# A change to a kernel

A Trainium2 kernel in raw Bass. Each change is traced through the code before it is run; then its result is given, and at the end why.

## The inputs

From the reference program:

~~~python
kernel_name = 'mk_seq_preln_d2_jaxref_r8_26b24a'
~~~

The reference program's inputs, by name, type and shape:

~~~text
L0_attn_x: float32 [2, 1024, 128]
L0_attn_ln_scale: float32 [128]
L0_attn_ln_bias: float32 [128]
L0_attn_Wq: float32 [128, 1024]
L0_attn_Wkv: float32 [128, 512]
L0_attn_qn_scale: float32 [64]
L0_attn_qn_bias: float32 [64]
L0_attn_kn_scale: float32 [64]
L0_attn_kn_bias: float32 [64]
L0_attn_Wout: float32 [1024, 128]
L0_ffn_W1: float32 [8, 128, 512]
L0_ffn_b1: float32 [8, 512]
L0_ffn_W2: float32 [8, 512, 128]
L0_ffn_b2: float32 [8, 128]
L0_ffn_Wr: float32 [128, 8]
L0_ffn_br: float32 [8]
L0_ffn_gamma: float32 [128]
L0_ffn_beta: float32 [128]
L1_attn_key_in: float32 [256, 4, 128]
L1_attn_value_in: float32 [256, 4, 128]
L1_attn_ln_g: float32 [128]
L1_attn_ln_b: float32 [128]
L1_attn_Wu: float32 [256, 128]
L1_attn_bu: float32 [256]
L1_attn_Wv: float32 [256, 128]
L1_attn_bv: float32 [256]
L1_attn_Wb: float32 [128, 128]
L1_attn_bb: float32 [128]
L1_attn_qqw: float32 [128]
L1_attn_qqb: float32 [128]
L1_attn_qkw: float32 [128]
L1_attn_qkb: float32 [128]
L1_attn_lqw: float32 [128]
L1_attn_lqb: float32 [128]
L1_attn_lkw: float32 [128]
L1_attn_lkb: float32 [128]
L1_attn_Wo: float32 [128, 256]
L1_attn_bo: float32 [128]
L1_attn_w_rel: float32 [127]
L1_ffn_w_gate: int32 [384, 128]
L1_ffn_w_up: int32 [384, 128]
L1_ffn_w_down: int32 [128, 384]
~~~

## The kernel

This version passes the check below. Parts that the changes do not touch are left out, as marked.

~~~python
from contextlib import ExitStack
import numpy as np
import concourse.bass as bass
from concourse import mybir
F32 = mybir.dt.float32
F32R = mybir.dt.float32r
I32 = mybir.dt.int32
U32 = mybir.dt.uint32
ALU = mybir.AluOpType
ACT = mybir.ActivationFunctionType
AX_X = mybir.AxisListType.X
P = 128
BATCH, SEQ, DIM = 2, 1024, 128
TILES = SEQ // P
HEADS, GROUPS, DH = 16, 4, 64
INNER, KV = HEADS * DH, GROUPS * DH
# ... lines 17 to 20 left out
EH, S = 256, 128
UVB = 2 * EH + S
CHUNK = 64
HID1 = 384
HT = HID1 // P
SCALE1 = 1.0 / 127.0
LN_EPS, ATT_EPS = 1e-5, 1e-6
TURNED = HEADS // 2 + GROUPS
UNITS = 4
BLOCKS = HEADS // 2 * TILES // 2
BODY = 4
BODIES = BLOCKS // BODY
# ... lines 33 to 38 stand in the diff
CHUNKS = BATCH * TILES // T
PAIRED = [0, 2, 1, 3]
LNS = 4 * CHUNKS
W_UVB, W_O, W_GATE, W_UP, W_DOWN, W_TILES = 0, 5, 7, 10, 13, 16
def column(v):
    return v.rearrange("(p a) -> p a", a=1)
def row(v):
    return v.rearrange("(a n) -> a n", a=1)
def everywhere(v, parts=P):
    return v.partition_broadcast(parts)
def over_last(t, n):
    return t.unsqueeze(2).broadcast_to([t.shape[0], t.shape[1], n])
def over_mid(t, m):
    return t.unsqueeze(1).broadcast_to([t.shape[0], m, t.shape[1]])
def build(nc, a, turn, out):
    with ExitStack() as ctx:
        def sb(name, shape, dt=F32, where=ctx):
            return where.enter_context(nc.sbuf_tensor(name, shape, dt))
        def sem(name):
            return ctx.enter_context(nc.semaphore(name))
        psum = ctx.enter_context(nc.psum_tensor("psum", [P, 4096], F32))
        x = sb("x", [P, BATCH, TILES, DIM])
        xv = [a["L0_attn_x"][b].rearrange("(p j) d -> p j d", j=TILES) for b in range(BATCH)]
        ident = sb("ident", [P, P])
        wt = sb("wt", [P, W_TILES * P])
        gamma = sb("gamma", [P, DIM])
        beta = sb("beta", [P, DIM])
# ... lines 66 to 76 left out
        first_layer(nc, a, xv, x, ident, wt, psum, sb, sem, shared)
        rest(nc, a, x, ident, wt, psum, sb, sem, out, shared, turn)
def first_layer(nc, a, xv, x, ident, wt, psum, sb, sem, c):
    with ExitStack() as own:
        def mine(name, shape, dt=F32):
            return sb(name, shape, dt, own)
        wqkv = mine("wqkv", [P, QKV])
        wmean = mine("wmean", [P, NORMED])
        wout = mine("wout", [P, HEADS // 2, DIM])
# ... lines 86 to 92 left out
        qh = mine("qh", [P, HEADS // 2, SEQ], F32R)
        ql = mine("ql", [P, HEADS // 2, SEQ], F32R)
        kh = mine("kh", [P, GROUPS, SEQ], F32R)
        kl = mine("kl", [P, GROUPS, SEQ], F32R)
        vb = mine("vb", [P, GROUPS, TILES, DH])
        qs = [mine(f"qs{i}", [P, UNITS, P], F32R) for i in range(BODY)]
        qm = [mine(f"qm{i}", [P, UNITS, P], F32R) for i in range(BODY)]
        kg = mine("kg", [P, SEQ], F32R)
        kgl = mine("kgl", [P, SEQ], F32R)
        vg = mine("vg", [P, TILES, DH])
        PT = TILES * 2 * QB
        space = mine("space", [P, 12 * SEQ])
        pt = [space[:, i * PT:(i + 1) * PT].rearrange("p (k q) -> p k q", k=TILES) for i in range(2)]
        work = space[:, 2 * PT:]
        acc = [work[:, i * 2 * QB:(i + 1) * 2 * QB] for i in range(2)]
        ot = [work[:, (4 + i) * QB:(5 + i) * QB] for i in range(2)]
# ... lines 109 to 115 stand in the diff
        spaces = []
        for size in (NORMED * DH, SEQ, TURNED * P, TURNED * P, TURNED * P, NORMED * DH, NORMED * DH):
            spaces.append(space[:, at:at + size])
            at += size
        hsq = spaces[0]
        xnt = spaces[1]
        qn = spaces[2][:, 0:INNER].rearrange("p (h d) -> p h d", d=DH)
        kn = spaces[2][:, INNER:].rearrange("p (g t d) -> p g t d", t=2, d=DH)
        t1 = [t.rearrange("p (h q) -> p h q", q=P) for t in spaces[3:5]]
        qk_raw = spaces[5:7]
        cen = [space[:, (3 + i) * SEQ:(4 + i) * SEQ].rearrange("p (j d) -> p j d", d=DIM) for i in range(BATCH)]
        sq = [space[:, (5 + i) * SEQ:(6 + i) * SEQ] for i in range(BATCH)]
# ... lines 128 to 136 left out
        dve_step = sem("dve_step")
# ... lines 138 to 156 left out
        v_made = sem("v_made")
# ... lines 158 to 165 left out
        q_in = [sem(f"q_in{i}") for i in range(BODY)]
        k_in = [sem(f"k_in{i}") for i in range(4)]
        v_in = [sem(f"v_in{i}") for i in range(4)]
        scored = sem("scored")
        max_made = sem("max_made")
        max_turned = sem("max_turned")
        max_placed = sem("max_placed")
        key_scored = sem("key_scored")
        exp_made = sem("exp_made")
        pool_added = sem("pool_added")
        late_added = sem("late_added")
        pv_made = sem("pv_made")
        sums_made = sem("sums_made")
        rinv_made = sem("rinv_made")
        ot_made = sem("ot_made")
        y_made = sem("y_made")
        x_added = sem("x_added")
# ... lines 183 to 189 left out
        biases = [a["L1_attn_bu"][0:P], a["L1_attn_bu"][P:EH], a["L1_attn_bv"][0:P], a["L1_attn_bv"][P:EH], a["L1_attn_bb"]]
        small += [(c["uvb_bias"][:, e:e + 1], column(v)) for e, v in enumerate(biases)]
        small += [(c["qk_cols"][:, n:n + 1], column(a[f"L1_attn_{v}"])) for n, v in enumerate(("qqw", "qkw", "qqb", "qkb"))]
        mine_small = [(aln_s[:, :], column(a["L0_attn_ln_scale"])), (aln_b[:, :], column(a["L0_attn_ln_bias"])),
                      (wout[:, :, :], a["L0_attn_Wout"].rearrange("(h p) d -> p h d", p=P))]
        for half in range(2):
            rows = slice(half * DH, (half + 1) * DH)
# ... lines 197 to 204 stand in the diff
        def exists(beta, part, back):
            return {"first": beta >= back, "mid": True, "last": beta < back}[part]
        block = own.enter_context(nc.Block())
        @block.sync
        def _(sp):
            sp.dma_start(x[:, 0], xv[0]).then_inc(x_in[0], 16)
            sp.dma_start(x[:, 1], xv[1]).then_inc(x_in[1], 16)
# ... lines 212 to 217 left out
            with sp.Fori(0, BATCH) as b:
                def load_q(i, beta, wait=True):
                    n = BODY * i + beta
                    to = beta % BODY
                    if wait:
                        sp.wait_ge(key_scored, (b * BLOCKS + n - BODY + 1) * TILES)
                    at = bass.ds(n * QB, QB)
                    for h in range(2):
                        rows, cols = slice(h * DH, (h + 1) * DH), slice(2 * h, 2 * h + 2)
                        high = qh[rows, :, :].bitcast(F32).rearrange("p h q -> p (h q)")[:, at]
                        low = ql[rows, :, :].bitcast(F32).rearrange("p h q -> p (h q)")[:, at]
                        for dst, src in ((qs[to][0:DH, cols, :], high), (qs[to][DH:P, cols, :], low), (qm[to][0:DH, cols, :], high)):
                            sp.dma_start(dst.rearrange("p u q -> p (u q)").bitcast(F32), src).then_inc(q_in[to], 16)
                def load_k(i, quarter, wait=True):
                    if wait:
                        sp.wait_ge(key_scored, (b * BLOCKS + BODY * i - 1) * TILES + 2 * quarter + 2)
                    at = slice(quarter * QB, (quarter + 1) * QB)
                    sp.dma_start(kg[:, at].bitcast(F32), kh[:, :, at].bitcast(F32)[:, bass.ds(i // 2, 1), :].rearrange("p g k -> p (g k)")).then_inc(k_in[quarter], 16)
                    sp.dma_start(kgl[0:KR, at].bitcast(F32), kl[0:KR, :, at].bitcast(F32)[:, bass.ds(i // 2, 1), :].rearrange("p g k -> p (g k)")).then_inc(k_in[quarter], 16)
                def load_v(i, quarter, wait=True):
                    if wait:
                        sp.wait_ge(pv_made, (b * BLOCKS + BODY * i - 1) * TILES + 2 * quarter + 2)
                    at = slice(2 * quarter, 2 * quarter + 2)
                    sp.dma_start(vg[:, at, :], vb[:, i // 2, at, :]).then_inc(v_in[quarter], 16)
                def body(i, last):
# ... lines 243 to 252 stand in the diff
                for t in range(4):
                    for made in (keys_low_made, v_made):
                        sp.wait_ge(made, TILES * b + 2 * t + 2)
                    load_k(0, t, wait=False)
                    load_v(0, t, wait=False)
                    for made in (high_made, low_made):
                        sp.wait_ge(made, TILES * b + 2 * t + 2)
# ... lines 260 to 262 left out
                with sp.Fori(1, BODIES - 1) as i:
                    body(i, last=False)
                body(BODIES - 1, last=True)
        @block.gpsimd
        def _(pool):
            pool.memset(ident[:, :], 0.0).then_inc(pool_step, 1)
            pool.memset(c["ones_square"][:, :], 1.0).then_inc(pool_step, 1)
            pool.wait_ge(pool_step, 1)
            pool.affine_select(out=ident[:, :], in_=ident[:, :], compare_op=ALU.not_equal, fill=1.0, base=0,
                               pattern=[[-1, P]], channel_multiplier=1).then_inc(ident_made, 1)
            pool.wait_ge(ident_made, 1)
            pool.memset(kl[DH:KR, :, :].bitcast(F32), 1.0).then_inc(pool_step, 1)
            pool.wait_ge(pool_step, 3)
            with pool.Fori(0, BATCH) as b:
                def high(j):
                    at = slice(j * P, (j + 1) * P)
                    pool.wait_ge(t1_keys_made, TILES * b + j + 1)
                    pool.sem_inc(pool_step, 1)
                    pool.tensor_scalar(kh[:, :, at], t1[j % 2][:, HEADS // 2:, :], 1.0, 0.0, ALU.mult, ALU.add)\
                        .then_inc(keys_high_made, 1)
                    pool.wait_ge(keys_high_made, TILES * b + j + 1)
                    pool.tensor_tensor(kl[0:DH, :, at], t1[j % 2][0:DH, HEADS // 2:, :], kh[0:DH, :, at].bitcast(F32),
# ... lines 285 to 287 left out
                    pool.tensor_scalar(qh[:, :, at], t1[j % 2][:, 0:HEADS // 2, :], 1.0, 0.0, ALU.mult, ALU.add)\
                        .then_inc(high_made, 1)
                for j in range(TILES):
                    pool.wait_ge(kn_made, TILES * b + j + 1)
                    pool.sem_inc(pool_step, 1)
                    pool.tensor_scalar(kn[:, :, 1, :], kn[:, :, 0, :], 1.0, 0.0, ALU.mult, ALU.add).then_inc(twin_made, 1)
# ... lines 294 to 296 left out
                def slot(i, beta, part):
                    if not exists(beta, part, 1):
                        return
                    m = b * BLOCKS + BODY * i + beta - 1
                    par = (beta - 1) % 2
                    for kt in range(1, TILES if part != "last" else LATE):
                        pool.wait_ge(exp_made, m * TILES + kt + 1)
                        if kt == 1:
                            if exists(beta, part, 3):
                                pool.wait_ge(sums_made, m - 1)
                        else:
                            pool.wait_ge(pool_added, m * (TILES - 1) + kt - 1)
                        pool.tensor_tensor(acc[par], pt[par][:, 0, :] if kt == 1 else acc[par], pt[par][:, kt, :], ALU.add)\
                            .then_inc(pool_added, 1)
                for beta in range(BODY):
                    slot(0, beta, "first")
                with pool.Fori(1, BODIES) as i:
                    for beta in range(BODY):
                        slot(i, beta, "mid")
                slot(BODIES, 0, "last")
        @block.tensor
        def _(pe):
            pe.wait_ge(ident_made, 1)
            for b in range(BATCH):
                pe.wait_ge(xn_made, b + 1)
                for j in range(TILES):
                    last = pe.transpose(psum[:, b * SEQ + j * P:b * SEQ + (j + 1) * P], cen[b][:, j, :], ident[:, :])
# ... lines 324 to 326 left out
            for t in range(W_TILES):
                last = pe.transpose(psum[:, 2 * SEQ + t * P:2 * SEQ + (t + 1) * P], raw[:, t * P:(t + 1) * P], ident[:, :])
# ... lines 329 to 331 left out
            with pe.Fori(0, BATCH) as b:
                def project(j):
                    if j:
                        pe.wait_ge(raw_made, TILES * b + j)
                        pe.wait_ge(v_made, TILES * b + j)
# ... lines 337 to 344 left out
                pe.wait_ge(x_added, FIRST + b * BLOCKS)
                for j in range(TILES):
                    if j + 2 < TILES:
                        project(j + 2)
                    pe.wait_ge(qn_made, TILES * b + j + 1)
                    if j:
                        pe.wait_ge(t1_made, TILES * b + j)
                    pe.wait_ge(twin_made, TILES * b + j + 1)
                    for h in range(TURNED):
                        last = pe.transpose(qnt[:, h * P:(h + 1) * P], spaces[2][:, h * P:(h + 1) * P], ident[:, :])
# ... lines 355 to 398 stand in the diff
                        for h in range(2):
# ... lines 400 to 440 stand in the diff
            act.dma_start(raw[:, 0:2 * P].rearrange("p (t d) -> p t d", t=2), a["L1_attn_Wu"].rearrange("(t p) d -> p t d", p=P)).then_inc(r_in, 16)
            act.dma_start(raw[:, 2 * P:4 * P].rearrange("p (t d) -> p t d", t=2), a["L1_attn_Wv"].rearrange("(t p) d -> p t d", p=P)).then_inc(r_in, 16)
            act.dma_start(raw[:, 4 * P:5 * P], a["L1_attn_Wb"]).then_inc(r_in, 16)
            act.dma_start(raw[:, W_O * P:W_GATE * P], a["L1_attn_Wo"]).then_inc(r_in, 16)
            act.dma_start(rawi[:, 0:HID1].rearrange("p (t d) -> p t d", t=HT), a["L1_ffn_w_gate"].rearrange("(t p) d -> p t d", p=P)).then_inc(r_in, 16)
            act.dma_start(rawi[:, HID1:2 * HID1].rearrange("p (t d) -> p t d", t=HT), a["L1_ffn_w_up"].rearrange("(t p) d -> p t d", p=P)).then_inc(r_in, 16)
            act.dma_start(rawi[:, 2 * HID1:3 * HID1], a["L1_ffn_w_down"]).then_inc(r_in, 16)
# ... lines 448 to 454 left out
            for b in range(BATCH):
                act.wait_ge(xn_turned, b + 1)
                act.activation((xnt, xkeep)[b], psum[:, b * SEQ:(b + 1) * SEQ], ACT.Identity, bias=aln_b[:, 0:1], scale=aln_s[:, 0:1])\
                   .then_inc((xnt_made, keep_made)[b], 1)
            act.wait_ge(w_turned, 1)
            act.activation(wt[:, 0:SEQ], psum[:, 2 * SEQ:3 * SEQ], ACT.Copy)
            act.activation(wt[:, SEQ:2 * SEQ], psum[:, 3 * SEQ:4 * SEQ], ACT.Copy).then_inc(w_kept, 1)
            with act.Fori(0, BATCH) as b:
                def scale(j):
                    act.wait_ge(qn_turned, TILES * b + j + 1)
                    if j >= 2:
                        act.wait_ge(high_made, TILES * b + j - 1)
                        act.wait_ge(low_made, TILES * b + j - 1)
                        act.wait_ge(keys_low_made, TILES * b + j - 1)
                    act.activation(t1[j % 2][:, HEADS // 2:, :].rearrange("p h q -> p (h q)"), qnt[:, HEADS // 2 * P:], ACT.Identity,
                                   bias=qk_o[:, 1:2], scale=qk_s[:, 1:2]).then_inc(t1_keys_made, 1)
                    act.activation(t1[j % 2][:, 0:HEADS // 2, :].rearrange("p h q -> p (h q)"), qnt[:, 0:HEADS // 2 * P], ACT.Identity,
                                   bias=qk_o[:, 0:1], scale=qk_s[:, 0:1]).then_inc(t1_made, 1)
                def out_of_psum(j):
# ... lines 474 to 476 left out
                    act.activation(qk_raw[j % 2], qkv[:, 0:NORMED * DH], ACT.Copy).then_inc(raw_made, 1)
                    act.activation(vb[:, :, j, :], qkv[:, NORMED * DH:QKV].rearrange("p (g d) -> p g d", d=DH), ACT.Copy).then_inc(v_made, 1)
                out_of_psum(0)
                for j in range(TILES):
# ... lines 481 to 485 left out
                    act.activation(hst[:, 1, :], hst[:, 0, :], ACT.Sqrt, bias=eps[:, 0:1], scale=1.0 / DH).then_inc(hroot_made, 1)
                    if j:
                        scale(j - 1)
                scale(TILES - 1)
                def slot(i, beta, part):
                    if not exists(beta, part, 1):
                        return
                    m = b * BLOCKS + BODY * i + beta - 1
                    par = (beta - 1) % 2
                    for kt in range(TILES):
                        act.wait_ge(key_scored, m * TILES + kt + 1)
                        if exists(beta, part, 3):
# ... lines 498 to 504 stand in the diff
                    for beta in range(BODY):
                        slot(i, beta, "mid")
                slot(BODIES, 0, "last")
# ... lines 508 to 515 stand in the diff
                dve.tensor_reduce(st[:, b, 0, :], xb, AX_X, ALU.add).then_inc(dve_step, 1)
                dve.wait_ge(dve_step, steps + 1)
                dve.tensor_scalar(st[:, b, 0, :], st[:, b, 0, :], 1.0 / DIM, None, ALU.mult).then_inc(dve_step, 1)
                dve.wait_ge(dve_step, steps + 2)
                dve.tensor_tensor(cen[b], xb, over_last(st[:, b, 0, :], DIM), ALU.subtract).then_inc(cen_made, 1)
                steps += 2
            for b in range(BATCH):
                dve.wait_ge(sq_made, b + 1)
                dve.tensor_reduce(st[:, b, 1, :], sq[b].rearrange("p (j d) -> p j d", d=DIM), AX_X, ALU.add).then_inc(dve_step, 1)
                steps += 1
                dve.wait_ge(dve_step, steps)
                dve.tensor_scalar(st[:, b, 1, :], st[:, b, 1, :], (1.0 + ATT_EPS) / DIM, ATT_EPS * LN_EPS, ALU.mult, ALU.add).then_inc(var_made, 1)
            for b in range(BATCH):
                dve.wait_ge(root_made, b + 1)
                dve.reciprocal(st[:, b, 3, :], st[:, b, 2, :]).then_inc(dve_step, 1)
                steps += 1
                dve.wait_ge(dve_step, steps)
                dve.tensor_tensor(cen[b], cen[b], over_last(st[:, b, 3, :], DIM), ALU.mult).then_inc(xn_made, 1)
            dve.wait_ge(r_in, 16 * N_RAW)
            dve.tensor_scalar(raw[:, W_GATE * P:], rawi[:, :], SCALE1, None, ALU.mult).then_inc(w_float, 1)
            dve.wait_ge(w_in, 32)
            heads = wqkv[:, 0:NORMED * DH].rearrange("p (h d) -> p h d", d=DH)
            dve.tensor_reduce(wmean[:, :], heads, AX_X, ALU.add).then_inc(dve_step, 1)
            dve.wait_ge(dve_step, steps + 1)
            dve.tensor_scalar(wmean[:, :], wmean[:, :], 1.0 / DH, None, ALU.mult).then_inc(dve_step, 1)
            dve.wait_ge(dve_step, steps + 2)
            dve.tensor_tensor(heads, heads, over_last(wmean[:, :], DH), ALU.subtract).then_inc(w_centred, 1)
            dve.wait_ge(c_in, 16 * N_SMALL)
            dve.tensor_scalar(qk_s[:, 0:1], qk_s[:, 0:1], DH ** -0.5, None, ALU.mult).then_inc(dve_step, 1)
            dve.tensor_scalar(qk_o[:, 0:1], qk_o[:, 0:1], DH ** -0.5, None, ALU.mult).then_inc(dve_step, 1)
            dve.wait_ge(shared_in, 16 * len(small))
            dve.wait_ge(keep_made, 1)
            with dve.Fori(0, BATCH) as b:
# ... lines 549 to 552 left out
                for j in range(TILES):
                    n = TILES * b + j
                    dve.wait_ge(hsq_made, n + 1)
                    dve.tensor_reduce(hst[:, 0, :], hsq.rearrange("p (h d) -> p h d", d=DH), AX_X, ALU.add)\
                       .then_inc(hsum, 1)
                    dve.wait_ge(hroot_made, n + 1)
                    dve.reciprocal(hst[:, 2, :], hst[:, 1, :]).then_inc(hinv_made, 1)
                    dve.wait_ge(hinv_made, n + 1)
                    if j:
                        dve.wait_ge(qn_turned, n)
                    dve.wait_ge(raw_made, n + 1)
                    heads_raw = qk_raw[j % 2].rearrange("p (h d) -> p h d", d=DH)
                    dve.tensor_tensor(kn[:, :, 0, :], heads_raw[:, HEADS:, :], over_last(hst[:, 2, HEADS:], DH), ALU.mult).then_inc(kn_made, 1)
                    dve.tensor_tensor(qn, heads_raw[:, 0:HEADS, :], over_last(hst[:, 2, 0:HEADS], DH), ALU.mult).then_inc(qn_made, 1)
                    if j >= 2:
                        low(j - 2)
# ... lines 569 to 606 stand in the diff
                    slot(0, beta, "first")
                with dve.Fori(1, BODIES) as i:
# ... lines 609 to 614 stand in the diff
                for kt in range(LATE + 1, TILES):
                    dve.wait_ge(exp_made, m * TILES + kt + 1)
                    if kt > LATE + 1:
                        dve.wait_ge(late_added, b * (TILES - LATE - 2) + kt - LATE - 1)
                    if kt == TILES - 1:
# ... lines 620 to 626 stand in the diff
    with ExitStack() as own:
        def mine(name, shape, dt=F32):
            return sb(name, shape, dt, own)
        stats = mine("stats", [P, LNS, T, 6])
        mv = mine("mv", [P, LNS, T, 2])
        inv = mine("inv", [P, LNS, 2, T])
        minus = mine("minus", [P, CHUNKS, T])
        half_power = mine("half_power", [P, 2 * T])
# ... lines 635 to 667 left out
        exp_made = sem("exp2_made")
# ... lines 669 to 710 left out
        def wide(m):
            return psum[:, (m % 4) * CW:(m % 4 + 1) * CW]
        def by_token(m):
            return psum[:, (4 + m % 2) * CW:(5 + m % 2) * CW]
        def other(m):
            return psum[:, (6 + m % 2) * CW:(7 + m % 2) * CW]
        FIRST_IN = CHUNKS * UP
        FIRST_PAIR = FIRST_IN + CHUNKS * IN
        def wait_wide(pe, m):
# ... lines 720 to 724 left out
            elif m < FIRST_PAIR:
# ... lines 726 to 731 left out
        OTHER = ([("rows", n) for n in range(8)]
# ... lines 733 to 735 left out
        def wait_other(pe, m):
# ... lines 737 to 741 left out
            elif kind == "turned_q":
# ... lines 743 to 765 left out
        def _(pool):
# ... lines 767 to 769 left out
            def root(k, both=False):
                roots[0] += 1
                pool.wait_ge(var_made, roots[0])
                flat = inv[:, k, 0:2 if both else 1, :].rearrange("p s t -> p (s t)")
                pool.tensor_tensor(flat, flat, half_power[:, 0:2 * T if both else T], ALU.pow).then_inc(inv_made, 1)
            def shortcut(ch):
# ... lines 776 to 778 left out
                pool.tensor_tensor(minus[:, ch, :], mv[:, k, :, 0], inv[:, k, 0, :], ALU.mult).then_inc(pool_step, 1)
                pool.tensor_tensor(xb[:, ch, :, :], xc(ch), over_mid(bo[:, :], T), ALU.add).then_inc(pool_step, 1)
                pool.wait_ge(pool_step, 1 + 4 * ch + 2)
                pool.tensor_scalar(minus[:, ch, :], minus[:, ch, :], -1.0, 0.0, ALU.mult, ALU.add).then_inc(pool_step, 1)
                pool.wait_ge(pool_step, 1 + 4 * ch + 3)
                for t in range(T):
                    last = pool.tensor_scalar(yb[:, t, :], xc(ch)[:, t, :], inv[:, k, 0, t:t + 1], minus[:, ch, t:t + 1], ALU.mult, ALU.add)
                last.then_inc(pool_step, 1)
                pool.wait_ge(pool_step, 1 + 4 * ch + 4)
                pool.tensor_tensor(xb[:, ch, :, :], xb[:, ch, :, :], yb[:, :, :], ALU.add).then_inc(short_made, 1)
            def products(h):
# ... lines 790 to 792 left out
                for n, (l, m) in ((1, (1, 0)), (2, (1, 1))):
                    last = pool.tensor_tensor(vu[:, n, :, :], uvb[:, 2 * m + h, 2:4, :], uvb[:, 2 * l + h, 0:2, :], ALU.mult)
# ... lines 795 to 797 left out
            for ch in range(CHUNKS):
                pool.tensor_tensor(xb[:, ch, :, :], xc(ch), over_mid(beta[:, :], T), ALU.add).then_inc(beta_added, 1)
            for ch in range(CHUNKS):
                root(CHUNKS + ch)
                root(2 * CHUNKS + ch, both=True)
# ... lines 803 to 810 left out
        def _(pe):
# ... lines 812 to 816 left out
            def turn(n, ch):
                pe.wait_ge(rows_made, n + 1)
                at = next_other()
                for t in range(T):
                    last = pe.transpose(at[:, t * P:(t + 1) * P], y0[:, ch, t, :], ident[:, :])
# ... lines 822 to 939 left out
        def _(act):
            def keep(n, ch, scale=None, bias=None, total=None):
                act.wait_ge(rows_turned, n + 1)
                at = other(OTHER.index(("rows", n)))
                if scale is None:
                    act.activation(turned[:, ch, :], at, ACT.Copy, **({} if total is None else dict(accum_out=total))).then_inc(rows_kept, 1)
                else:
                    act.activation(turned[:, ch, :], at, ACT.Identity, bias=bias, scale=scale).then_inc(rows_kept, 1)
# ... lines 948 to 962 left out
            def relus(h):
                for i, n in enumerate((0, 2, 1)):
# ... lines 965 to 967 left out
                    act.activation(kern[:, n, :], other(OTHER.index(("dots", 4 * h + i + 1))), ACT.Relu, bias=c["rel"][:, n:n + 1],
                                   scale=1.0 / CHUNK).then_inc(relu_made, 1)
# ... lines 970 to 977 left out
            for b in range(BATCH):
# ... lines 979 to 981 left out
                act.activation(router[:, b, 2, :], router[:, b, 1, :], ACT.Exp, accum_out=wv[:, b, 2:3]).then_inc(exp_made, 1)
                act.wait_ge(shifted, 2 * b + 2)
                act.activation(router[:, b, 6, 0:1], router[:, b, 5, 0:1], ACT.Exp).then_inc(exp_w, 1)
# ... lines 985 to 1005 left out
        def _(dve):
            steps = [0]
            def link(ins):
                steps[0] += 1
                ins.then_inc(step, 1)
                dve.wait_ge(step, steps[0])
            def moments(k, rows, eps, outer=0.0):
# ... lines 1013 to 1018 left out
                last = dve.tensor_scalar(inv[:, k, 0, :], mv[:, k, :, 1], eps, None, ALU.add)
                if outer:
                    last = dve.tensor_scalar(inv[:, k, 1, :], mv[:, k, :, 1], 1.0 + outer, outer * eps, ALU.mult, ALU.add)
                last.then_inc(var_made, 1)
            def normalise(k, rows, ch, which=0):
                dve.wait_ge(inv_made, k + 1)
                for t in range(T):
                    last = dve.tensor_scalar(y0[:, ch, t, :], rows[:, t, :], mv[:, k, t, 0:1], inv[:, k, which, t:t + 1], ALU.subtract, ALU.mult)
                last.then_inc(rows_made, 1)
            def route(b):
                r = router[:, b, :, :]
                dve.wait_ge(logits_made, b + 1)
                link(dve.scalar_tensor_tensor(out=r[:, 0, :], in0=by_token(b)[0:1, 0:EXPERTS], scalar=1.0 / SEQ, in1=br[:, :],
                                              op0=ALU.mult, op1=ALU.add))
                link(dve.tensor_reduce(wv[:, b, 3:4], r[:, 0, :], AX_X, ALU.max))
                dve.tensor_scalar(r[:, 1, :], r[:, 0, :], wv[:, b, 3:4], None, ALU.subtract).then_inc(shifted, 1)
                dve.wait_ge(exp_made, b + 1)
                link(dve.reciprocal(wv[:, b, 2:3], wv[:, b, 2:3]))
                link(dve.tensor_scalar(r[:, 3, :], r[:, 2, :], wv[:, b, 2:3], None, ALU.mult))
# ... lines 1038 to 1041 left out
                link(dve.tensor_scalar(r[:, 6, 1:2], r[:, 6, 0:1], 1.0, None, ALU.add))
                link(dve.reciprocal(wv[:, b, 0:1], r[:, 6, 1:2]))
                dve.tensor_tensor(wv[:, b, 1:2], wv[:, b, 0:1], r[:, 6, 0:1], ALU.mult).then_inc(wv_made, 1)
            def weigh(b):
# ... lines 1046 to 1049 left out
                for k in range(TOP):
                    dve.tensor_scalar(w2s[:, b, k, :, :], w2s[:, b, k, :, :], wb[:, b, k:k + 1], None, ALU.mult)
                link(dve.tensor_scalar(b2w[:, b, 0, :], b2s[:, b, 0, :], wv[:, b, 0:1], None, ALU.mult))
                dve.scalar_tensor_tensor(out=b2w[:, b, 1, :], in0=b2s[:, b, 1, :], scalar=wv[:, b, 1:2], in1=b2w[:, b, 0, :],
                                         op0=ALU.mult, op1=ALU.add).then_inc(w2_scaled, 1)
            def after_ffn(ch):
# ... lines 1056 to 1058 left out
                dve.tensor_tensor(y, by_token(ch).rearrange("p (t d) -> p t d", d=DIM), y, ALU.add).then_inc(token_out, 1)
                dve.wait_ge(token_out, ch + 1)
                moments(k, y, LN_EPS)
                for t in range(T):
                    last = dve.scalar_tensor_tensor(out=y[:, t, :], in0=y[:, t, :], scalar=mv[:, k, t, 0:1], in1=gamma[:, :],
                                                    op0=ALU.subtract, op1=ALU.mult)
# ... lines 1065 to 1067 left out
                for t in range(T):
                    last = dve.scalar_tensor_tensor(out=xc(ch)[:, t, :], in0=y[:, t, :], scalar=inv[:, k, 0, t:t + 1], in1=xb[:, ch, t, :],
                                                    op0=ALU.mult, op1=ALU.add)
# ... lines 1071 to 1075 left out
                for t in range(T):
                    last = dve.tensor_scalar(y[:, t, :], xc(ch)[:, t, :], mv[:, k, t, 0:1], inv[:, k, 1, t:t + 1], ALU.subtract, ALU.mult)
                last.then_inc(rows_made, 1)
            def gau_heads(h):
# ... lines 1080 to 1082 left out
                for l, n in ((1, 0), (0, 1), (0, 0), (1, 1)):
                    last = dve.tensor_scalar(heads[:, l, n, :], uvb[:, 2 * l + h, IN - 1, :], c["qk_cols"][:, n:n + 1],
                                             c["qk_cols"][:, 2 + n:3 + n], ALU.mult, ALU.add)
                last.then_inc(heads_made, 1)
            def gau_same(h):
                dve.wait_ge(heads_made, h + 1)
                dve.tensor_tensor(prod[:, 0, :], heads[:, 0, 0, :], heads[:, 0, 1, :], ALU.mult).then_inc(prod_made, 1)
                dve.tensor_tensor(prod[:, 2, :], heads[:, 1, 0, :], heads[:, 1, 1, :], ALU.mult).then_inc(prod_made, 1)
            def gau_cross(h):
                dve.wait_ge(turned_q, h + 1)
                dve.tensor_tensor(prod[:, 1, :], other(OTHER.index(("turned_q", 4 * h))), heads[:, 0, 1, :], ALU.mult).then_inc(prod_made, 1)
                link(dve.tensor_tensor(vu[:, 0, :, :], uvb[:, h, 2:4, :], uvb[:, h, 0:2, :], ALU.mult))
            def gau_mix(h, between=lambda k: None):
# ... lines 1096 to 1099 left out
                dve.tensor_tensor(mix[:, 0, :, :], vu[:, 0, :, :], over_mid(kern[:, 0, :], 2), ALU.mult)
                between(0)
                dve.tensor_tensor(vu[:, 1, :, :], vu[:, 1, :, :], over_mid(kern[:, 1, :], 2), ALU.mult)
                between(1)
                link(dve.tensor_tensor(vu[:, 2, :, :], vu[:, 2, :, :], over_mid(kern[:, 2, :], 2), ALU.mult))
                dve.tensor_tensor(mix[:, 1, :, :], vu[:, 1, :, :], vu[:, 2, :, :], ALU.add).then_inc(mix_made, 1)
                between(2)
            def add_gau(n):
# ... lines 1108 to 1110 left out
                dve.tensor_tensor(xc(ch), by_token(n).rearrange("p (t d) -> p t d", d=DIM), xb[:, ch, :, :], ALU.add).then_inc(token_out, 1)
# ... lines 1112 to 1115 left out
            def gate_times_up(n, k):
# ... lines 1117 to 1119 left out
                dve.tensor_tensor(hid1[n % 2][:, k, :], wide(FIRST_PAIR + 2 * (n * HT + k) + 1), gate[n % 2][:, k, :], ALU.mult)\
# ... lines 1121 to 1140 left out
            for ch in range(CHUNKS):
# ... lines 1142 to 1144 left out
                dve.tensor_tensor(y, y, over_mid(by_token(ch // 2)[:, 2 * P:3 * P], T), ALU.add).then_inc(b2_added, 1)
# ... lines 1146 to 1174 left out
def turn_of_position_1():
    half = S // 2
# ... lines 1177 to 1179 left out
    at = np.arange(half)
# ... lines 1181 to 1200 left out
~~~

## The check

Each version is built for the chip and then run in the instruction-level simulator with its race detector on. The run must end, and the outputs must be finite and agree with the reference within bounds. A version can fail by a data race, a semaphore race, a deadlock, NaN or inf, wrong values, a read of memory that it has not written, or a refusal by the build. The simulator fills memory that was never written with NaN and refuses most reads of bytes that still belong to an earlier tile.

## Change 1, to the kernel above

~~~diff
--- before.py
+++ after.py
@@ -33,6 +33,7 @@
 QB = 2 * P
 KR = DH + UNITS
 LATE = 5
+HALF = TILES // 2
 FIRST = 1
 T = 4
 CW = T * P
@@ -109,7 +110,7 @@
         rinv = work[:, 6 * QB:7 * QB]
         late = work[:, 7 * QB:9 * QB]
         xkeep = space[:, 11 * SEQ:]
-        nmx = mine("nmx", [P, UNITS])
+        nmx = [work[:, 9 * QB + i * DH:9 * QB + (i + 1) * DH] for i in range(2)]
         raw = space[:, 7 * SEQ:9 * SEQ]
         rawi = space[:, 9 * SEQ:9 * SEQ + (W_TILES - W_GATE) * P].bitcast(I32)
         at = 0
@@ -197,8 +198,8 @@
             mine_small += [(qk_s[rows, 0:1], column(a["L0_attn_qn_scale"])), (qk_s[rows, 1:2], column(a["L0_attn_kn_scale"])),
                            (qk_o[rows, 0:1], column(a["L0_attn_qn_bias"])), (qk_o[rows, 1:2], column(a["L0_attn_kn_bias"]))]
         N_RAW, N_SMALL = 7, len(mine_small)
-        scores = [psum[:, SEQ * i:SEQ * (i + 1)] for i in range(2)]
-        key_scores = [psum[:, 2 * SEQ + 512 * i:2 * SEQ + 512 * (i + 1)] for i in range(2)]
+        scores = psum[:, 0:SEQ]
+        key_scores = [psum[:, SEQ + 512 * i:SEQ + 512 * (i + 1)] for i in range(HALF)]
         outp = [psum[:, 3 * SEQ + 512 * i:3 * SEQ + 512 * (i + 1)] for i in range(2)]
         qkv = psum[:, 0:QKV]
         qnt = psum[:, QKV:QKV + TURNED * P]
@@ -243,10 +244,9 @@
                     load_q(i, 2)
                     for quarter in range(4):
                         load_k(i, quarter)
-                        if quarter:
-                            load_v(i, quarter - 1)
                     load_q(i, 3)
-                    load_v(i, 3)
+                    for quarter in range(4):
+                        load_v(i, quarter)
                     if not last:
                         load_q(i, 4)
                         load_q(i, 5)
@@ -355,44 +355,42 @@
                     last.then_inc(qn_turned, 1)
                 pe.wait_ge(t1_made, TILES * b + TILES)
                 pe.wait_ge(keys_high_made, TILES * b + TILES)
+                pe.wait_ge(v_made, TILES * b + TILES)
                 def unit_scores(i, beta, part, u):
                     n = b * BLOCKS + BODY * i + beta
                     if u == 0:
                         pe.wait_ge(q_in[beta], 96 * (b * BODIES + i + 1))
-                        if not (part == "first" and beta == 0):
-                            pe.wait_ge(max_placed, n)
-                    if not (part == "first" and beta == 0 and u < 2):
-                        pe.wait_ge(max_made, n * UNITS + u - 1)
+                    if not (part == "first" and beta == 0 and u == 0):
+                        pe.wait_ge(max_made, n * UNITS + u)
                     for half in range(2):
                         cols = slice(half * 512, half * 512 + 512)
-                        last = pe.matmul(scores[u % 2][:, cols], qs[beta][:, u, :], kh[:, i // 2, cols], start=True, stop=True)
+                        last = pe.matmul(scores[:, cols], qs[beta][:, u, :], kh[:, i // 2, cols], start=True, stop=True)
                     last.then_inc(scored, 1)
-                def tile_scores(i, beta, part, kt):
-                    m, to = b * BLOCKS + BODY * i + beta - 1, (beta - 1) % BODY
+                def tile_scores(i, beta, part, back, kt):
+                    m, to = b * BLOCKS + BODY * i + beta - back, (beta - back) % BODY
                     if kt == 0:
                         pe.wait_ge(max_placed, m + 1)
                     if kt % 2 == 0:
-                        pe.wait_ge(k_in[kt // 2], 32 * (b * BODIES + (i if beta else i - 1) + 1))
-                    if not (part == "first" and beta == 1 and kt < 2):
-                        pe.wait_ge(exp_made, m * TILES + kt - 1)
+                        pe.wait_ge(k_in[kt // 2], 32 * (b * BODIES + (i if beta >= back else i - 1) + 1))
+                    if not (part == "first" and beta == 1 and kt < HALF):
+                        pe.wait_ge(exp_made, m * TILES + kt - HALF + 1)
                     keys = slice(kt * P, (kt + 1) * P)
-                    pe.matmul(key_scores[kt % 2], kg[:, keys], qs[to][:, :, :].rearrange("p u q -> p (u q)"), start=True, stop=False)
-                    pe.matmul(key_scores[kt % 2], kgl[0:KR, keys], qm[to][0:KR, :, :].rearrange("p u q -> p (u q)"),
+                    pe.matmul(key_scores[kt % HALF], kg[:, keys], qs[to][:, :, :].rearrange("p u q -> p (u q)"), start=True, stop=False)
+                    pe.matmul(key_scores[kt % HALF], kgl[0:KR, keys], qm[to][0:KR, :, :].rearrange("p u q -> p (u q)"),
                               start=False, stop=True).then_inc(key_scored, 1)
-                def tile_values(i, beta, part, back, kt):
-                    m, par = b * BLOCKS + BODY * i + beta - back, (beta - back) % 2
-                    if not exists(beta, part, 1) or (part == "first" and beta == 1):
-                        pe.wait_ge(exp_made, m * TILES + kt + 1)
+                def tile_values(i, beta, part, kt):
+                    m, par = b * BLOCKS + BODY * i + beta - 2, beta % 2
+                    pe.wait_ge(exp_made, m * TILES + kt + 1)
                     if kt % 2 == 0:
-                        pe.wait_ge(v_in[kt // 2], 16 * (b * BODIES + (i if beta >= back else i - 1) + 1))
-                    if kt == 0 and exists(beta, part, 3):
+                        pe.wait_ge(v_in[kt // 2], 16 * (b * BODIES + (i if beta >= 2 else i - 1) + 1))
+                    if kt == 0 and exists(beta, part, 4):
                         pe.wait_ge(x_added, FIRST + m - 1)
                     for h in range(2):
                         last = pe.matmul(outp[par][h * DH:(h + 1) * DH, 0:QB], vg[:, kt, :], pt[par][:, kt, h * QB:(h + 1) * QB],
                                          start=(kt == 0), stop=(kt == TILES - 1))
                     last.then_inc(pv_made, 1)
                 def sums(i, beta, part):
-                    m, par = b * BLOCKS + BODY * i + beta - 2, (beta - 2) % 2
+                    m, par = b * BLOCKS + BODY * i + beta - 2, beta % 2
                     pe.wait_ge(pool_added, (m + 1) * (TILES - 1))
                     terms = [acc[par]] + ([late] if part == "last" and beta == 1 else [])
                     for k, term in enumerate(terms):
@@ -400,41 +398,46 @@
                             last = pe.matmul(outp[par][h * DH:(h + 1) * DH, QB:2 * QB], c["ones_square"][:, 0:DH],
                                              term[:, h * QB:(h + 1) * QB], start=(k == 0), stop=(k == len(terms) - 1))
                     last.then_inc(sums_made, 1)
-                def turn_maxima(i, beta):
-                    pe.wait_ge(max_made, (b * BLOCKS + BODY * i + beta + 1) * UNITS)
-                    pe.matmul(scores[0][DH:KR, 0:P], nmx[:, :], ident[:, :], start=True, stop=True).then_inc(max_turned, 1)
+                def turn_maxima(i, beta, part):
+                    n = b * BLOCKS + BODY * i + beta
+                    pe.wait_ge(max_made, n * UNITS)
+                    if exists(beta, part, 2):
+                        pe.wait_ge(exp_made, (n - 2) * TILES + HALF + 1)
+                    pe.matmul(key_scores[0][DH:P, 0:P], nmx[(beta - 1) % 2][:, :], ident[:, :], start=True, stop=True)\
+                      .then_inc(max_turned, 1)
                 def project_out(i, beta):
-                    m, par = b * BLOCKS + BODY * i + beta - 2, (beta - 2) % 2
+                    m, par = b * BLOCKS + BODY * i + beta - 3, (beta - 3) % 2
                     pe.wait_ge(ot_made, m + 1)
                     for t in range(2):
                         last = pe.matmul(outp[par][:, QB + t * P:QB + (t + 1) * P], ot[par][:, t * P:(t + 1) * P],
-                                         wout[:, (i if beta >= 2 else i - 1), :], start=True, stop=True)
+                                         wout[:, (i if beta >= 3 else i - 1), :], start=True, stop=True)
                     last.then_inc(y_made, 1)
                 def slot(i, beta, part):
-                    for pair in range(TILES // 2):
-                        both = (2 * pair, 2 * pair + 1)
-                        if part != "last" and pair < UNITS // 2:
-                            for u in both:
-                                unit_scores(i, beta, part, u)
-                        if exists(beta, part, 1):
-                            for kt in both:
-                                tile_scores(i, beta, part, kt)
-                        back = 1 if pair else 2
+                    for half in range(2):
+                        back = 1 if half else 2
+                        tiles = range(0, HALF) if half else range(HALF, TILES)
+                        if part != "last":
+                            unit_scores(i, beta, part, 2 * half)
                         if exists(beta, part, back):
-                            for kt in both:
-                                tile_values(i, beta, part, back, (kt - 2) % TILES)
-                        if pair == 1 and exists(beta, part, 2):
-                            sums(i, beta, part)
-                        if pair == 2 and part != "last":
-                            turn_maxima(i, beta)
-                        if pair == 3 and exists(beta, part, 2):
-                            project_out(i, beta)
+                            for kt in tiles:
+                                tile_scores(i, beta, part, back, kt)
+                        if part != "last":
+                            unit_scores(i, beta, part, 2 * half + 1)
+                        if half == 0 and exists(beta, part, 1):
+                            turn_maxima(i, beta, part)
+                        if exists(beta, part, 2):
+                            for kt in range(half * HALF, (half + 1) * HALF):
+                                tile_values(i, beta, part, kt)
+                    if exists(beta, part, 2):
+                        sums(i, beta, part)
+                    if exists(beta, part, 3):
+                        project_out(i, beta)
                 for beta in range(BODY):
                     slot(0, beta, "first")
                 with pe.Fori(1, BODIES) as i:
                     for beta in range(BODY):
                         slot(i, beta, "mid")
-                for beta in range(2):
+                for beta in range(3):
                     slot(BODIES, beta, "last")
         @block.scalar
         def _(act):
@@ -498,7 +501,7 @@
                             if kt == 0:
                                 act.wait_ge(pool_added, (m - 1) * (TILES - 1))
                             act.wait_ge(pv_made, (m - 2) * TILES + kt + 1)
-                        act.activation(pt[par][:, kt, :], key_scores[kt % 2], ACT.Exp).then_inc(exp_made, 1)
+                        act.activation(pt[par][:, kt, :], key_scores[kt % HALF], ACT.Exp).then_inc(exp_made, 1)
                 for beta in range(BODY):
                     slot(0, beta, "first")
                 with act.Fori(1, BODIES) as i:
@@ -508,8 +511,11 @@
         @block.vector
         def _(dve):
             dve.memset(eps[:, :], ATT_EPS)
+            for i in range(2):
+                dve.memset(nmx[i][:, :], 0.0).then_inc(dve_step, 1)
             dve.sem_inc(x_added, FIRST)
-            steps = 0
+            steps = 2
+            dve.wait_ge(dve_step, steps)
             for b in range(BATCH):
                 xb = x[:, b, :, :]
                 dve.wait_ge(x_in[b], 16)
@@ -569,38 +575,45 @@
                 low(TILES - 2)
                 def slot(i, beta, part):
                     n = b * BLOCKS + BODY * i + beta
-                    def add(m, par):
+                    def largest(u):
+                        dve.wait_ge(scored, n * UNITS + u + 1)
+                        dve.tensor_reduce(nmx[beta % 2][:, u:u + 1], scores, AX_X, ALU.max, negate=True).then_inc(max_made, 1)
+                    def add():
+                        m, par = n - 4, beta % 2
                         dve.wait_ge(y_made, m + 1)
                         dve.wait_ge(x_added, FIRST + m)
-                        c_at = (beta - 3) % BODY
-                        at = x[:, b, 2 * c_at:2 * c_at + 2, :]
+                        at = x[:, b, 2 * beta:2 * beta + 2, :]
                         dve.tensor_tensor(at, at, outp[par][:, QB:2 * QB].rearrange("p (t d) -> p t d", d=DIM), ALU.add)\
                            .then_inc(x_added, 1)
+                    def invert(t):
+                        m, par = n - 3, (beta - 3) % 2
+                        if t == 0:
+                            dve.wait_ge(sums_made, m + 1)
+                        dve.reciprocal(rinv[:, t * P:(t + 1) * P], outp[par][:, QB + t * P:QB + (t + 1) * P]).then_inc(rinv_made, 1)
+                    def place():
+                        dve.wait_ge(max_turned, n)
+                        dve.tensor_tensor(qm[(beta - 1) % BODY][DH:KR, :, :], over_mid(key_scores[0][DH:KR, 0:P], UNITS),
+                                          over_last(ident[DH:KR, DH:KR], P), ALU.mult).then_inc(max_placed, 1)
+                    def scale():
+                        m, par = n - 3, (beta - 3) % 2
+                        dve.wait_ge(rinv_made, 2 * (m + 1))
+                        dve.tensor_tensor(ot[par], outp[par][:, 0:QB], rinv, ALU.mult).then_inc(ot_made, 1)
+                    if exists(beta, part, 4):
+                        add()
                     if part != "last":
-                        for u in range(UNITS):
-                            dve.wait_ge(scored, n * UNITS + u + 1)
-                            if u == 0 and not (part == "first" and beta == 0):
-                                dve.wait_ge(max_turned, n)
-                            dve.tensor_reduce(nmx[:, u:u + 1], scores[u % 2], AX_X, ALU.max, negate=True).then_inc(max_made, 1)
-                            if u == 1 and exists(beta, part, 3):
-                                add(n - 3, (beta - 3) % 2)
-                    elif exists(beta, part, 3):
-                        add(n - 3, (beta - 3) % 2)
-                    if exists(beta, part, 2):
-                        m, par = n - 2, (beta - 2) % 2
-                        dve.wait_ge(sums_made, m + 1)
-                        dve.reciprocal(rinv, outp[par][:, QB:2 * QB]).then_inc(rinv_made, 1)
-                    if exists(beta, part, 2):
-                        m, par = n - 2, (beta - 2) % 2
-                        dve.wait_ge(rinv_made, m + 1)
-                        dve.wait_ge(pv_made, (m + 1) * TILES)
-                        if exists(beta, part, 4):
-                            dve.wait_ge(y_made, m - 1)
-                        dve.tensor_tensor(ot[par], outp[par][:, 0:QB], rinv, ALU.mult).then_inc(ot_made, 1)
+                        largest(0)
+                    if exists(beta, part, 3):
+                        invert(0)
                     if part != "last":
-                        dve.wait_ge(max_turned, n + 1)
-                        dve.tensor_tensor(qm[beta][DH:KR, :, :], over_mid(scores[0][DH:KR, 0:P], UNITS),
-                                          over_last(ident[DH:KR, DH:KR], P), ALU.mult).then_inc(max_placed, 1)
+                        largest(1)
+                    if exists(beta, part, 1):
+                        place()
+                    if exists(beta, part, 3):
+                        invert(1)
+                        scale()
+                    if part != "last":
+                        largest(2)
+                        largest(3)
                 slot(0, 0, "first")
                 low(TILES - 1)
                 for beta in range(1, BODY):
@@ -609,6 +622,7 @@
                     for beta in range(BODY):
                         slot(i, beta, "mid")
                 slot(BODIES, 0, "last")
+                slot(BODIES, 1, "last")
                 dve.tensor_copy(xnt, xkeep).then_inc(xnt_made, 1)
                 m = (b + 1) * BLOCKS - 1
                 tiles = pt[(BLOCKS - 1) % 2]
@@ -620,7 +634,7 @@
                         dve.wait_ge(pool_added, m * (TILES - 1) + LATE - 1)
                     dve.tensor_tensor(late, tiles[:, LATE, :] if kt == LATE + 1 else late, tiles[:, kt, :], ALU.add)\
                        .then_inc(*((late_added, 1) if kt < TILES - 1 else (pool_added, TILES - LATE)))
-                for beta in (1, 2):
+                for beta in (2, 3):
                     slot(BODIES, beta, "last")
 def rest(nc, a, x, ident, wt, psum, sb, sem, out, c, turn):
     gamma, beta, bo, ones, br, wr = c["gamma"], c["beta"], c["bo"], c["ones_square"], c["br"], c["wr"]
~~~

### Trace

1. Hunks in order.
- `HALF = 4` is added.
- `nmx` goes from its own [P,4] buffer to two [P,64] slices of `work`.
- `scores` becomes one buffer (banks 0-1). `key_scores` becomes four banks (2-5). `outp` stays in banks 6-7.
- The `load_v` calls move after `load_q(i, 3)`.
- The PE slot is rewritten: tiles 4-7 of a block are scored one slot later, values trail by two blocks, projection by three, and one more last slot is added. A `v_made` wait is added.
- ACT indexes `key_scores[kt % HALF]`.
- DVE gets two memsets on `dve_step`, a reordered slot, `rinv_made` twice per block, and moved last slots.

2. Where does `nmx` lie, and who writes it? `2 * PT` = 8192, so `nmx` covers columns 8192+2304 = 10496 to 10624. `late` ends at 10496, `rawi` at 9216+1152 = 10368, `qk_raw[1]` at 9472, and `xkeep` starts at 11264. No printed view overlaps it. Lines 128 to 136 are left out. The matmul reads all 64 columns. Columns 4-63 come from the memsets, which DVE waits for with `dve.wait_ge(dve_step, steps)` at 2. PE reads only after `max_made`, so they are written.

3. Does `steps = 2` keep the later counts right? The first reduce waits for `steps + 1` = 3 after two memsets and itself, and every printed wait is relative to `steps`. Lines 549 to 552 are left out.

4. Is the turning matmul legal? `nmx` [128,64] against `ident` [128,128] gives [64,128], written to `key_scores[0][DH:P, 0:P]`: start partition 64, 64 rows, one bank. Row 64+u holds column u of `nmx`, which is the row that `place` reads.

5. In the batch loop, bank 2 now has four users: qkv, scores, exp reads and turned maxima.
- Start of a batch: qkv is banks 0-2 and qnt banks 3-5. PE waits for `v_made` and `t1_made` at TILES*b+TILES, and the raw copy is covered through `raw_made`, then `qn_made`.
- Turn in slot n: the last tile put there is kt=4 of block n-2. The wait `(n - 2) * TILES + HALF + 1` is exactly its exp. At n=1 there is no such tile.
- `place` reads after `max_turned` n. Tile 0 of block n-1 overwrites it only after `max_placed` m+1 = n. Between them PE writes banks 6/7 and 0/1 only.
- Reuse of four banks: `m * TILES + kt - HALF + 1` is the exp four tiles earlier.

6. Banks 0-1 have a single buffer. Unit u waits for `max_made` n*4+u, so every earlier reduction is done. The exception is u=0 of a batch's first block. For batch 1, PE has passed `max_made` 128 in slot 32's `turn_maxima`.

7. The removed `max_turned` wait before DVE's first reduction of a block guarded `nmx`. Slot n writes `nmx[n%2]`, which held block n-2. Its turn is in PE slot n-1, and DVE waited for `max_turned` n-1 in that slot's `place`. That closes the overwrite.

8. Can PE and DVE meet in an `outp` bank? In slot n, values and sums of block n-2 use parity n%2, and so does `add` of block n-4. `tile_values` waits for `x_added` FIRST+m-1 = FIRST+n-3, the count left by that add. DVE's `invert` and `scale` of block n-3 use the other bank; PE writes there only in `project_out`, after `ot_made` m+1. The next slot's values there wait for that block's add. For n=2 and 3 of batch 1, `pe.wait_ge(x_added, FIRST + b * BLOCKS)` covers the old batch.

9. Accumulation groups: the PSUM page of the Trainium skill says a start clears the whole bank's bits in the written quadrants. Sums now start after all eight value tiles of the block, and projection after sums, so no open group loses its bits. With `late`, the two terms of a half accumulate in the same quadrants, and the two halves use separate quadrants.

10. Removed waits in `scale`. `pv_made` is gone, but `invert(0)` waits for `sums_made`, and the sums follow the values on PE; the TensorE page states that matmuls complete in program order. `y_made` m-1 is gone too: the same slot's `add` waits for `y_made` n-3, which covers the projection of n-5 that read this `ot`. The same wait orders the previous `scale`'s read of `rinv` before the new halves are written. `scale` waits for 2*(m+1), both halves.

11. Does anything wait in a circle? PE slot n, with what each needs:
- unit 1: `largest(0)`.
- turn: the previous block's maxima and an exp of tiles just scored.
- unit 2: `largest(1)`.
- tiles 0-3: `place`.
- unit 3: `largest(2)`, which follows `scale` on DVE.
- projection: `scale`.

DVE's `add` and `invert(0)` need only PE slot n-1. Slot 0 has no turn or place, so DVE reaches `low(TILES - 1)` once block 0's four units are reduced. Lines 260 to 262, the first q loads, are left out.

12. SP in a middle trip, i=1.
- `load_k` quarter 3 needs block 3's tile 7, scored in slot 5's first half; block 4's tiles need the keys in slot 5's second half and slot 6.
- `load_q(1, 3)` needs blocks through 3, the same point, and is used in slot 7.
- `load_v` needs block 3's values in slot 5 and is used in slot 6.
- `load_q(1, 4)` needs block 4 scored, slot 6, and is used in slot 8.

Each load is released before the instruction that needs it. The key wait picks `i if beta >= back else i - 1`: at beta=1, back=2 the block is 3, needing the old count; at beta=2 it is 4, the new one.

13. Exp buffers: exp of block m waits for pool sums of m-2 and `pv_made` (m-2)*8+kt+1, produced in PE slot m, before the tiles of m are scored. Pool's reuse of `acc` waits for `sums_made` m-1, also slot m.

14. Last slots. PE slot 32 scores block 30 tiles 4-7, turns 31, scores 31 tiles 0-3, and sums 30. Slot 33 finishes 31 and sums it with `late`. Slot 34 projects 31. DVE slot 33 inverts block 30 after `sums_made` 31, so pt[0] is fully read before `tensor_copy(xnt, xkeep)` overwrites columns 1280-2304 of it. Late adds need exps of block 31, whose scores come in slot 33 before its values. DVE slots 34 and 35 add blocks 30 and 31. `wout` index i-1 = 7 for block 31 at beta=2 is right, and `x[:, b, 2 * beta...]` is block n-4's own position.

15. Weighing. The riskiest new access is the turning matmul into bank 2, shared with exp reads. The wait `exp_made` (n-2)*TILES+HALF+1 closes it on one side and `max_placed` on the other. No fault was found on the printed lines; what remains uncertain is in left-out lines. The forecast is a pass.

Verdict before the run: it passes the check (chance of passing: 87 in 100).

### Result

The version passed the check. It also gave the right result on a Trainium2 chip.

## Why change 1 passed

A near version failed with a data race:

~~~text
PsumBankConflict: PSUM bank conflict (core 0): PE WRITE(psum) and the earlier Activation READ(psum) both use PSUM bank 2, partitions 0-31, and nothing orders them: the earlier instruction is Activation instruction #66 and engine PE is only synchronized with Activation instructions through #64.
Prior Instruction I-2378 : ACT Activation wait:S[key_scored]>=R[Activation_tmp_2375] out=[dt.float32@space_set+1024:[[12288, 128], [1, 512]]] in=[dt.float32@psum_set+1024:[[4096, 128], [1, 512]], 0, 1, 0] func=ActivationFunctionType.Exp  update:S[exp_made]++1
[cut]
~~~

From that version to this one (the hunks that bear on the fault; 5 others are left out):

~~~diff
--- before.py
+++ after.py
@@ -499,5 +502,5 @@
                                 act.wait_ge(pool_added, (m - 1) * (TILES - 1))
                             act.wait_ge(pv_made, (m - 2) * TILES + kt + 1)
-                        act.activation(pt[par][:, kt, :], key_scores[kt % 2], ACT.Exp).then_inc(exp_made, 1)
+                        act.activation(pt[par][:, kt, :], key_scores[kt % HALF], ACT.Exp).then_inc(exp_made, 1)
                 for beta in range(BODY):
                     slot(0, beta, "first")
~~~

Scores of one block now rotate through four PSUM banks. PE writes `key_scores[kt % HALF]` and, before reusing a bank, waits for `exp_made` at `m * TILES + kt - HALF + 1`, the exp four tiles earlier. That count protects a bank only if ACT reads tile kt from the same bank. The line that keeps this is `act.activation(pt[par][:, kt, :], key_scores[kt % HALF], ACT.Exp)`.

The near version left `key_scores[kt % 2]` there. Its message shows an exp writing `space_set+1024`, which is kt = 2 of `pt[0]` at 512 columns per tile. It reads `psum_set+1024`, which is `key_scores[0]`, bank 2; with `HALF` the read starts at column 2048, bank 4. PE is synchronized through #64 and the reader is #66, two later. That fits tile 4: it waits for the exp of tile 0 and writes bank 2 while the exp of tile 2 may still read it. The PE instruction is cut, so tile 4 is likely, not named.

The rule comes from the code's wait counts and the message; the PSUM page also forbids two engines in one bank and quadrant at once.

The turning matmul as printed in this version does not fit the message: it writes bank 2 only from partition 64 up, and the message names partitions 0-31. Five other hunks between the two versions are not printed and are not weighed here.

The trace in hindsight. Step 5 decided most of it: bank 2's users in the batch loop and "the exp four tiles earlier" recount correctly, with (n-2)*8+5 before the turn and `max_placed` n before tile 0. That reuse argument needs ACT and PE to share the modulus. Step 1 records ACT's `key_scores[kt % HALF]`, but no later step tests the match, and step 15 named the turning matmul as riskiest.

The columns 10496 and 10624, `max_made` 128, `x_added` FIRST+n-3 and the block numbers of slots 32 to 35 agree with the code.

Steps 2, 3 and 11 flag left-out lines; step 5's extent of `qkv` rests on the left-out `QKV`. The pass settles those doubts for the simulator, and the chip result was right too.

To carry over. When a PSUM rotation grows from two banks to four, check that the reading engine's index uses the same modulus as the writer's index and its reuse wait; the wait orders a bank only for the tile that the reader takes from it.
